# A change to a kernel

A Trainium2 kernel in raw Bass. Each change is traced through the code before it is run; then its result is given, and at the end why.

## The inputs

From the reference program:

~~~python
kernel_name = 'mk_adaln_ffn_d2_seqx_r8_7aae25'
~~~

The reference program's inputs, by name, type and shape:

~~~text
x: float32 [32, 32, 512]
condB_codebook: float32 [32]
itok_B_0_23: int32 [32]
L0_cond_weight: float32 [512, 512]
L0_cond_scale_log: float32 [512, 4, 1]
L0_cond_lora_A: float32 [64, 512]
L0_cond_lora_B: float32 [512, 64]
L0_ffn_weight_q4: int32 [8192, 16]
L0_ffn_weight_scale: float32 [8192, 1]
L0_ffn_bias: float32 [512]
L1_cond_W: float32 [512, 512]
L1_cond_b: float32 [512]
L1_cond_lora_As: float32 [32, 512, 16]
L1_cond_lora_Bs: float32 [32, 16, 512]
L1_ffn_W_gate: float16 [1792, 512]
L1_ffn_W_up: float16 [1792, 512]
L1_ffn_W_down: float16 [512, 1792]
~~~

## The kernel

This version passes the check below. Parts that the changes do not touch are left out, as marked.

~~~python
from contextlib import ExitStack
import concourse.bass as bass
from concourse import mybir
F32 = mybir.dt.float32
F32R = mybir.dt.float32r
F16 = mybir.dt.float16
BF16 = mybir.dt.bfloat16
I32 = mybir.dt.int32
ALU = mybir.AluOpType
ACT = mybir.ActivationFunctionType
AX_X = mybir.AxisListType.X
P = 128
T = 1024
D = 512
KT = D // P
NH = 2
N = T // NH
CODES = 32
CG = 4
RANK0 = 64
LORA0 = 32.0 / 64.0
GRP = 32
WARM_START = 5
WARM_MORE = 2
TINY = 1e-8
LIMIT = 3.4028234663852886e38
BEYOND = 64.0
R1 = 16
LORA1 = 32.0 / 16.0
SLOTS = 32
B = 32
TB = T // B
GB = P // R1
NG = B // GB
TG = GB * TB
M = 1792
MT = M // P
LAST_SLOT = 2
C_ID = 0
C_TRI = C_ID + P
C_IOTA = C_TRI + CODES
C_OWN = C_IOTA + CODES
C_BM = C_OWN + CODES
C_N = C_BM + TG
FIXED = 5
LOW, HIGH = slice(0, 2), slice(2, 4)
RING_LOW = ((0, LOW), (1, LOW), (0, HIGH), (1, HIGH), (0, LOW))
MORE_LOW, MORE_HIGH = (1, LOW), (0, HIGH)
RING_HIGH = ((1, HIGH), (0, LOW), (1, LOW), (0, HIGH), (1, HIGH))
MORE_MAX = CODES - 1 - FIXED
def build_program(nc, a, out):
    ctx = ExitStack()
    with ctx:
        def sb(name, shape, dt, stack=ctx):
            return stack.enter_context(nc.sbuf_tensor(name, shape, dt))
        def sem(name):
            return ctx.enter_context(nc.semaphore(name))
        con = sb("con", [P, C_N], F32)
        ones = sb("ones", [CODES, P], F32)
        codes_in = sb("codes_in", [1, CODES + 1], F32)
# ... lines 61 to 85 left out
        bias0 = sb("bias0", [P, KT], F32)
        bias1 = sb("bias1", [P, KT], F32)
        slot = sb("slot", [P, NG + 1], I32)
        slots = sb("slots", [1, B], I32)
        spare = sb("spare", [CODES, 2], F32)
        row16 = sb("row16", [P, NG], I32)
        row = sb("row", [P, NG], I32)
        x = sb("x", [P, KT, T], F32)
        wg_raw = sb("wg_raw", [P, KT, M], F16)
        wu_raw = sb("wu_raw", [P, KT, M], F16)
        w1_hi = sb("w1_hi", [P, KT, D], F32R)
        w1_lo = sb("w1_lo", [P, KT, D], F32R)
        ad_m = sb("ad_m", [P, 2 * TG], F32)
        ad_mhi = sb("ad_mhi", [P, 2 * TG], F32R)
        ad_mlo = sb("ad_mlo", [P, 2 * TG], F32R)
        def zone(name, size, *uses):
            got = []
            for use in uses:
                with ExitStack() as part:
                    got.append([sb(n, s, d, part) for n, s, d in use])
            sb(name, [P, size], F32)
            return got
        (w2t_hi, w2t_lo), (bd_hi, bd_lo) = zone(
            "zone_w2t", 2 * KT * D,
            [("w2t_hi", [P, KT - 1, D], F32R), ("w2t_lo", [P, KT - 1, D], F32R)],
            [("bd_hi", [P, NG, D], F32R), ("bd_lo", [P, NG, D], F32R)])
        (above,), (w01_hi, w01_lo), (ad_hi, ad_lo) = zone(
            "zone_above", 2 * KT * D,
            [("above", [P, 2, KT, D], F32R)],
            [("w01_hi", [P, KT, D], F32R), ("w01_lo", [P, KT, D], F32R)],
            [("ad_hi", [P, KT, D], F32R), ("ad_lo", [P, KT, D], F32R)])
        (w0, q, w2t, dsb), (w01,), (wc_hi, wc_lo, wd_raw), (gu_w, d_w) = zone(
            "zone_l0", 4 * KT * D,
            [("w0", [P, KT, D], F32), ("q", [P, KT, D], F32), ("w2t", [P, KT, D], F32), ("dsb", [P, KT, D], F32)],
            [("w01", [P, KT, D], F32)],
            [("wc_hi", [P, KT, D], F32R), ("wc_lo", [P, KT, D], F32R), ("wd_raw", [P, MT, D], F16)],
            [("gu_w", [P, 2, 2, KT, P], F32R), ("d_w", [P, 3, D], F32R)])
        (lora, idle, _, q4, s2, lev), (x_hi, x_lo), (c_hi, c_lo) = zone(
            "zone_x", 2 * KT * T,
            [("lora", [P, 2 * D], F32), ("idle", [P, N], BF16),
             ("beside_x_hi", [P, KT * T - 2 * D - N // 2], F32),
             ("q4", [P, 2, D], I32), ("s2", [P, 2, D], F32), ("lev", [P, KT, D], I32)],
            [("x_hi", [P, KT, T], F32R), ("x_lo", [P, KT, T], F32R)],
            [("c_hi", [P, KT, T], F32R), ("c_lo", [P, KT, T], F32R)])
        ((w1_raw, ad_raw, bd_raw), (x1_hi, x1_lo), (h, h_hi, h_lo, gact)) = zone(
            "zone_x1", 2 * KT * T,
            [("w1_raw", [P, KT, D], F32), ("ad_raw", [P, B, KT * R1], F32), ("bd_raw", [P, NG, D], F32)],
            [("x1_hi", [P, KT, T], F32R), ("x1_lo", [P, KT, T], F32R)],
            [("h", [P, 2, N], F32), ("h_hi", [P, 3, N], F32R), ("h_lo", [P, 3, N], F32R),
             ("gact", [P, 2, N], F32)])
        bank = [ctx.enter_context(nc.psum_tensor(f"bank{i}", [P, N], F32)) for i in range(8)]
        acc, delta, wc = bank[0:4], bank[4:8], bank[4:8]
        codes_in_ready, con_in, slog_in, lora_in, q4_in, s2_in = (sem(n) for n in (
            "codes_in_ready", "con_in", "slog_in", "lora_in", "q4_in", "s2_in"))
        w0_in = [sem(f"w0_in{i}") for i in range(KT)]
        x_in = [sem(f"x_in{i}") for i in range(KT)]
        w1_in, slot_in, bias_in, gate_up_in, down_in = (sem(n) for n in (
            "w1_in", "slot_in", "bias_in", "gate_up_in", "down_in"))
        ad_in, ad_late_in, slots_in, mask_in = sem("ad_in"), sem("ad_late_in"), sem("slots_in"), sem("mask_in")
        bd_in = [sem(f"bd_in{i}") for i in range(NG)]
        stored = sem("stored")
        names = ("tiny", "ones_set", "idle_set", "codes_made", "code_read", "sum_done", "last_done", "scale_made",
                 "rscale_made", "code0_made", "base_made", "delta_made", "dsb_made", "q_sum", "q_made", "first_scaled", "above_first", "above_low", "above_high",
                 "diag_made", "diag_act", "diag_first", "lora_padded", "low_used", "high_used", "place_made", "jump_made",
                 "levels", "w2t_made", "coded_made", "quant", "w01_hi_made", "w01_lo_made", "w2t_hi_made",
                 "w2t_lo_made", "row_made", "x_hi_made", "x_lo_made", "w1_hi_made", "w1_lo_made", "bd_hi_made",
                 "bd_lo_made", "ad_hi_made", "ad_lo_made", "wc_done", "wc_hi_made", "wc_lo_made", "x1_done",
                 "x1_made", "x1_hi_made", "x1_lo_made", "low_done", "ad_m_made", "ad_mhi_made", "ad_mlo_made",
                 "c_done", "c_hi_made", "c_lo_made", "gu_w_made", "d_w_made", "gate_done", "up_done",
                 "gact_made", "h_made", "h_hi_made", "h_lo_made", "down_done", "out_made", "jump_read",
                 "jump_hi_made", "jump_lo_made", "more_made", "rank_made", "more_low", "more_high")
        s = {n: sem(n) for n in names}
        block = ctx.enter_context(nc.Block())
        @block.sync
        def _(sp):
            sp.dma_start(codes_in[0:1, 0:CODES], a["codebook"]).then_inc(codes_in_ready, 16)
            sp.dma_start(lora[0:RANK0, :], a["lora"]).then_inc(lora_in, 16)
            for t in range(KT):
                sp.dma_start(w0[:, t, :], a["w0"][t]).then_inc(w0_in[t], 16)
            sp.dma_start(q4[:, :, :], a["q4"].rearrange("(w p) n -> p w n", p=P)).then_inc(q4_in, 16)
            for w in range(2):
                src = a["s2"][w * 8:(w + 1) * 8, :].unsqueeze(1).to_broadcast([8, 16, D])
                sp.dma_start(s2[:, w, :], src).then_inc(s2_in, 16)
            sp.dma_start(slots[:, :], a["slots"]).then_inc(slots_in, 16)
# ... lines 170 to 172 left out
            sp.dma_start(slot[:, :], a["slot"]).then_inc(slot_in, 16)
            sp.dma_start(con[:, C_BM:C_N], a["con"][:, C_BM:C_N]).then_inc(mask_in, 16)
            sp.dma_start(bias0[:, :], a["bias0"]).then_inc(bias_in, 16)
            sp.dma_start(bias1[:, :], a["bias1"]).then_inc(bias_in, 16)
            sp.wait_ge(slots_in, 16)
            for b in range(B // 2):
                slot_of = sp.value_load(slots[0:1, b:b + 1], min_val=0, max_val=SLOTS - 1)
                sp.dma_start(ad_raw[:, b, :], a["lora1_a"][bass.ds(slot_of, 1), :, :].rearrange("o p n -> (o p) n")
                             ).then_inc(ad_in, 16)
            sp.dma_start(wg_raw[:, :, :], a["wg"].rearrange("(k p) m -> p k m", p=P)).then_inc(gate_up_in, 16)
            sp.dma_start(wu_raw[:, :, :], a["wu"].rearrange("(k p) m -> p k m", p=P)).then_inc(gate_up_in, 16)
            sp.wait_ge(s["wc_done"], KT)
            sp.dma_start(wd_raw[:, :, :], a["wd"].rearrange("(t p) n -> p t n", p=P)).then_inc(down_in, 16)
            for m in range(KT):
# ... lines 187 to 193 left out
        def _(pool):
            pool.memset(lora[RANK0:P, :], 0.0).then_inc(s["lora_padded"], 1)
            pool.wait_ge(s["lora_padded"], 1)
            def first_of_loop(i, src, col):
                pool.tensor_scalar(diag[:, i, :], con[:, C_ID:C_ID + P], src[:, col:col + 1], None, ALU.mult
                                   ).then_inc(s["diag_made"], 1)
# ... lines 200 to 211 left out
            pool.wait_ge(slot_in, 16)
            pool.tensor_scalar(row16[:, :], slot[:, 0:NG], float(R1), 0.0, ALU.mult, ALU.add).then_inc(s["row_made"], 1)
            pool.wait_ge(s["row_made"], 1)
            pool.tensor_tensor(row[:, :], row16[:, :], slot[:, NG:NG + 1].to_broadcast([P, NG]), ALU.add
                               ).then_inc(s["row_made"], 1)
            pool.wait_ge(s["row_made"], 2)
            for g in range(NG):
                pool.indirect_dma_start(bd_raw[:, g, :], None, a["lora1_b"],
                                        bass.IndirectOffsetOnAxis(ap=row[:, g:g + 1], axis=0)).then_inc(bd_in[g], 16)
        @block.scalar
        def _(act):
            act.dma_start(slog[:, :], a["slog"]).then_inc(slog_in, 16)
            act.dma_start(con[:, 0:C_BM], a["con"][:, 0:C_BM]).then_inc(con_in, 16)
            act.wait_ge(s["ones_set"], 1)
            act.activation(spare[:, 0:1], ones[:, 0:1], ACT.Exp)
            act.wait_ge(slog_in, 16)
            act.activation(scale[:, :], slog[:, :], ACT.Exp).then_inc(s["scale_made"], 1)
            def diagonal_part(i, col):
                src, at = (jump, col + CODES) if i == 0 else (jump_lo, col)
                act.activation(diag[:, i, :], con[:, C_ID:C_ID + P], ACT.Copy,
                               scale=src[:, bass.ds(at, 1)]).then_inc(s["diag_made"], 1)
            def diagonal(e):
                act.wait_ge(s["high_used"], e - 3)
                diagonal_part(0, e)
                diagonal_part(1, e)
            def fixed_part(e, i, src, col):
                act.activation(diag_fixed[:, e, i, :], con[:, C_ID:C_ID + P], ACT.Copy, scale=src[:, col:col + 1]
                               ).then_inc(s["diag_act"], 1)
            def first_part(i, src, col):
                act.activation(diag_fixed[:, 0, i, :], con[:, C_ID:C_ID + P], ACT.Copy, scale=src[:, col:col + 1]
                               ).then_inc(s["diag_first"], 1)
            def lora_scaled(t):
                act.wait_ge(s["q_sum"], t + 1)
                act.activation(dsb[:, t, :], delta[t][:, :], ACT.Copy, scale=LORA0).then_inc(s["dsb_made"], 1)
            def first_scaled(g):
                at = slice(g * P, (g + 1) * P)
                return act.activation(q[:, 0, at], q[:, 0, at], ACT.Copy, scale=rscale[:, g:g + 1])
            def by_scale(t):
                act.wait_ge(s["q_sum"], t + 1)
                for g in range(CG):
                    at = slice(g * P, (g + 1) * P)
                    ins = act.activation(q[:, t, at], q[:, t, at], ACT.Copy, scale=rscale[:, t * CG + g:t * CG + g + 1])
                ins.then_inc(s["q_made"], 1)
            act.wait_ge(s["scale_made"], 1)
            act.wait_ge(s["code0_made"], 1)
            act.activation(base0[:, :], scale[:, :], ACT.Copy, scale=code0[:, 0:1]).then_inc(s["base_made"], 1)
            act.wait_ge(s["rscale_made"], 1)
            act.wait_ge(s["q_sum"], 1)
# ... lines 260 to 263 left out
            steps = slice(CODES, 2 * CODES)
            act.activation(jump_hi[:, :], bank[1][:, steps], ACT.Copy, scale=rpeak[:, 0:1]).then_inc(s["jump_hi_made"], 1)
            act.activation(jump[:, steps], bank[1][:, steps], ACT.Copy, scale=rpeak[:, 0:1]).then_inc(s["jump_read"], 1)
            act.activation(jump[:, 0:CODES], bank[1][:, 0:CODES], ACT.Copy, scale=rhalf[:, 0:1]
                           ).then_inc(s["jump_read"], 1)
# ... lines 269 to 285 left out
            def w2t_high(t):
                act.wait_ge(s["w2t_made"], t + 1)
                act.activation(w2t_hi[:, t - 1, :], w2t[:, t, :], ACT.Copy).then_inc(s["w2t_hi_made"], 1)
            def coded(t):
                if t < 2:
                    act.wait_ge(s["more_low"], more + 1)
                else:
                    act.wait_ge(s["high_used"], more + (2 + FIXED))
                for g in range(CG):
                    at, col = slice(g * P, (g + 1) * P), slice(t * CG + g, t * CG + g + 1)
                    ins = act.activation(w01[:, t, at], acc[t][:, at], ACT.Identity, bias=base0[:, col],
                                         scale=scale[:, col])
                ins.then_inc(s["coded_made"], 1)
            def w01_high(t):
                act.wait_ge(s["quant"], t + 1)
                act.activation(w01_hi[:, t, :], w01[:, t, :], ACT.Copy).then_inc(s["w01_hi_made"], 1)
            def x_high(n, k):
                act.wait_ge(x_in[k], 16)
                act.activation(x_hi[:, k, n * N:(n + 1) * N], x[:, k, n * N:(n + 1) * N], ACT.Copy
                               ).then_inc(s["x_hi_made"], 1)
            def w1_high(k):
                act.activation(w1_hi[:, k, :], w1_raw[:, k, :], ACT.Copy).then_inc(s["w1_hi_made"], 1)
            act.wait_ge(s["base_made"], 1)
            coded(0)
# ... lines 310 to 321 left out
            for k in range(KT):
                act.wait_ge(s["wc_done"], k + 1)
                act.wait_ge(s["w01_lo_made"], KT - 1)
                act.activation(wc_hi[:, k, :], wc[k][:, :], ACT.Copy, scale=2.0 / 15.0).then_inc(s["wc_hi_made"], 1)
            for k in range(KT):
                x_high(1, k)
            act.wait_ge(w1_in, 16)
            for k in range(KT):
                w1_high(k)
            for k in range(KT):
                if k == 0:
                    act.wait_ge(ad_in, 16 * (B // 2))
                    act.wait_ge(ad_late_in, 16 * (B // 2))
                act.activation(ad_hi[:, k, :].rearrange("p (b r) -> p b r", r=R1), ad_raw[:, :, k * R1:(k + 1) * R1],
                               ACT.Copy).then_inc(s["ad_hi_made"], 1)
            for g in range(NG):
                act.wait_ge(bd_in[g], 16)
                act.activation(bd_hi[:, g, :], bd_raw[:, g, :], ACT.Copy).then_inc(s["bd_hi_made"], 1)
            act.activation(spare[:, 1:2], ones[:, 0:1], ACT.Silu)
            act.wait_ge(s["w1_lo_made"], KT)
            act.wait_ge(s["ad_lo_made"], KT)
            act.wait_ge(s["bd_lo_made"], NG)
            def x1_high(i):
                n, m = i // KT, i % KT
                act.wait_ge(s["x1_made"], i + 1)
                act.activation(x1_hi[:, m, n * N:(n + 1) * N], x[:, m, n * N:(n + 1) * N], ACT.Copy
                               ).then_inc(s["x1_hi_made"], 1)
            def low_high(n):
                act.wait_ge(s["ad_m_made"], n + 1)
                if n:
                    act.wait_ge(s["c_done"], KT)
                act.activation(ad_mhi[:, :], ad_m[:, :], ACT.Copy).then_inc(s["ad_mhi_made"], 1)
            def c_high(i):
                n, m = i // KT, i % KT
                act.wait_ge(s["c_done"], i + 1)
                act.activation(c_hi[:, m, n * N:(n + 1) * N], bank[KT * n + m][:, :], ACT.Identity,
                               bias=bias1[:, m:m + 1]).then_inc(s["c_hi_made"], 1)
            for i in range(NH * KT):
                x1_high(i)
            low_high(0)
            act.wait_ge(bias_in, 32)
            for m in range(KT):
                c_high(m)
            low_high(1)
            act.wait_ge(gate_up_in, 32)
            def gate_weights(u, parity, col, first=False):
                if not first:
                    act.wait_ge(s["gate_done"], u - 1)
                act.activation(gu_w[:, parity, 0, :, :], wg_raw[:, :, bass.ds(col, P)], ACT.Copy
                               ).then_inc(s["gu_w_made"], 1)
            def up_weights(u, parity, col, first=False):
                if not first:
                    act.wait_ge(s["up_done"], u - 1)
                act.activation(gu_w[:, parity, 1, :, :], wu_raw[:, :, bass.ds(col, P)], ACT.Copy
                               ).then_inc(s["gu_w_made"], 1)
            for u in range(2):
                gate_weights(u, u, u * P, True)
                up_weights(u, u, u * P, True)
            for m in range(KT, 2 * KT):
                c_high(m)
            def hidden_last(u, parity):
                act.wait_ge(s["gate_done"], u + 1)
                act.wait_ge(s["h_made"], u - 1)
                act.activation(gact[:, parity, :], bank[2 * parity][:, :], ACT.Silu).then_inc(s["gact_made"], 1)
                act.wait_ge(s["h_made"], u + 1)
                act.activation(h_hi[:, LAST_SLOT, :], h[:, parity, :], ACT.Copy).then_inc(s["h_hi_made"], 1)
            def hidden(u, col2, parity, more=True):
                act.wait_ge(s["gate_done"], u + 1)
                if not (isinstance(u, int) and u < 2):
                    act.wait_ge(s["h_made"], u - 1)
                act.activation(gact[:, parity, :], bank[2 * parity][:, :], ACT.Silu).then_inc(s["gact_made"], 1)
# ... lines 393 to 395 left out
                if not (isinstance(u, int) and u < 2):
                    act.wait_ge(s["down_done"], u - 1)
                act.activation(h_hi[:, parity, :], h[:, parity, :], ACT.Copy).then_inc(s["h_hi_made"], 1)
                if more:
                    up_weights(u + 2, parity, col2)
            act.wait_ge(s["c_done"], 2 * KT)
            for n in range(NH):
                base = n * MT
# ... lines 404 to 414 left out
        def _(dve):
            steps = [0]
            def mark(ins):
                steps[0] += 1
                ins.then_inc(s["tiny"], 1)
                return steps[0]
            def after(number):
                dve.wait_ge(s["tiny"], number)
            def link(ins):
                after(mark(ins))
# ... lines 425 to 450 left out
            while d:
# ... lines 452 to 456 left out
                elif d == CODES // 16:
                    after(rpeak_made)
                    dve.tensor_scalar(code0[:, :], halved[:, 0:1], rpeak[:, 0:1], None, ALU.mult).then_inc(s["code0_made"], 1)
                else:
                    dve.wait_ge(s["scale_made"], 1)
# ... lines 462 to 467 left out
                d //= 2
            def diagonal_sum(col, i, src, mask):
                return dve.scalar_tensor_tensor(out=pick[:, i, :], in0=src[0:CODES, :], scalar=1.0,
                                                in1=con[0:CODES, mask:mask + CODES], op0=ALU.mult, op1=ALU.mult,
                                                accum_out=col[:, :])
# ... lines 473 to 487 left out
            def add_lora(t):
                dve.wait_ge(w0_in[t], 16)
                dve.wait_ge(s["delta_made"], t + 1)
                dve.scalar_tensor_tensor(out=q[:, t, :], in0=delta[t][:, :], scalar=LORA0, in1=w0[:, t, :],
                                         op0=ALU.mult, op1=ALU.add).then_inc(s["q_sum"], 1)
            def levels(high):
                w = lev[:, high:KT:2, :]
                if high:
                    dve.tensor_scalar(w, q4[:, :, :], 4, 15, ALU.logical_shift_right, ALU.bitwise_and
                                      ).then_inc(s["levels"], 1)
                else:
                    dve.tensor_scalar(w, q4[:, :, :], 15, None, ALU.bitwise_and).then_inc(s["levels"], 1)
            def compare_first(t):
                parity, place_of = RING_LOW[0]
                dve.tensor_scalar(above[:, parity, place_of.start + t, :], q[:, t, :], jump[:, 0:1], None, ALU.is_gt
                                  ).then_inc(s["above_first"], 1)
            def compare_low(e):
                parity, place_of = RING_LOW[e]
                if e >= 4:
                    dve.wait_ge(s["low_used"], e - 3)
                dve.tensor_scalar(above[:, parity, place_of, :], q[:, LOW, :], jump[:, e:e + 1], None, ALU.is_gt
                                  ).then_inc(s["above_low"], 1)
            def compare_high(e):
                parity, place_of = RING_HIGH[e]
                if e == 0:
                    dve.wait_ge(s["low_used"], 4)
                elif e == 1:
                    dve.wait_ge(s["low_used"], 5)
                elif e == 2:
                    dve.wait_ge(s["more_low"], more + 1)
                else:
                    dve.wait_ge(s["high_used"], more + (e - 1))
                dve.tensor_scalar(above[:, parity, place_of, :], q[:, HIGH, :], jump[:, e:e + 1], None, ALU.is_gt
                                  ).then_inc(s["above_high"], 1)
            def compare_more(e):
# ... lines 523 to 530 left out
                for i in range(2):
                    dve.wait_ge(s["q_made"], i + 1)
                    dve.tensor_scalar(above[:, parity, place_of.start + i, :], q[:, 2 + i, :], jump[:, bass.ds(e, 1)],
                                      None, ALU.is_gt).then_inc(s["more_high"], 1)
            def scaled(t):
                tile = q[:, t, :].rearrange("p (g n) -> p g n", g=CG)
                dve.wait_ge(s["q_sum"], t + 1)
                return mark(dve.tensor_tensor(
                    tile, tile, rscale[:, t * CG:(t + 1) * CG].unsqueeze(2).to_broadcast([P, CG, P]), ALU.mult))
# ... lines 540 to 547 left out
            def dequantised(t):
                dve.scalar_tensor_tensor(out=w2t[:, t, :], in0=lev[:, t, :], scalar=-7.5, in1=s2[:, t // 2, :],
                                         op0=ALU.add, op1=ALU.mult).then_inc(s["w2t_made"], 1)
            def w2t_low(t):
                dve.wait_ge(s["w2t_hi_made"], t)
                dve.tensor_tensor(w2t_lo[:, t - 1, :], w2t[:, t, :], w2t_hi[:, t - 1, :].bitcast(F32), ALU.subtract
                                  ).then_inc(s["w2t_lo_made"], 1)
            dve.wait_ge(s["jump_read"], 2)
            after(second_scaled)
# ... lines 557 to 569 left out
            def w01_low(t):
                dve.wait_ge(s["w01_hi_made"], t)
                dve.tensor_tensor(w01_lo[:, t, :], w01[:, t, :], w01_hi[:, t, :].bitcast(F32), ALU.subtract
                                  ).then_inc(s["w01_lo_made"], 1)
            def with_lora(t):
                dve.wait_ge(s["coded_made"], t + 1)
                dve.wait_ge(s["dsb_made"], t + 1)
                dve.tensor_tensor(w01[:, t, :], w01[:, t, :], dsb[:, t, :], ALU.add).then_inc(s["quant"], 1)
            def x_low(n, k):
                at = slice(n * N, (n + 1) * N)
                dve.wait_ge(s["x_hi_made"], n * KT + k + 1)
                dve.tensor_tensor(x_lo[:, k, at], x[:, k, at], x_hi[:, k, at].bitcast(F32), ALU.subtract
                                  ).then_inc(s["x_lo_made"], 1)
            compare_high(0)
            dve.wait_ge(q4_in, 16)
# ... lines 585 to 610 left out
            for k in range(KT):
                dve.wait_ge(s["wc_hi_made"], k + 1)
                if k == 0:
                    dve.wait_ge(s["quant"], KT)
                dve.scalar_tensor_tensor(out=wc_lo[:, k, :], in0=wc[k][:, :], scalar=2.0 / 15.0,
                                         in1=wc_hi[:, k, :].bitcast(F32), op0=ALU.mult, op1=ALU.subtract
                                         ).then_inc(s["wc_lo_made"], 1)
            for k in range(KT):
                x_low(1, k)
            for k in range(KT):
                dve.wait_ge(s["w1_hi_made"], k + 1)
                dve.tensor_tensor(w1_lo[:, k, :], w1_raw[:, k, :], w1_hi[:, k, :].bitcast(F32), ALU.subtract
                                  ).then_inc(s["w1_lo_made"], 1)
            for k in range(KT):
                dve.wait_ge(s["ad_hi_made"], k + 1)
                dve.tensor_tensor(ad_lo[:, k, :].rearrange("p (b r) -> p b r", r=R1), ad_raw[:, :, k * R1:(k + 1) * R1],
                                  ad_hi[:, k, :].bitcast(F32).rearrange("p (b r) -> p b r", r=R1), ALU.subtract
                                  ).then_inc(s["ad_lo_made"], 1)
            for g in range(NG):
                dve.wait_ge(s["bd_hi_made"], g + 1)
                dve.tensor_tensor(bd_lo[:, g, :], bd_raw[:, g, :], bd_hi[:, g, :].bitcast(F32), ALU.subtract
                                  ).then_inc(s["bd_lo_made"], 1)
            def x1_sum(i):
                n, m = i // KT, i % KT
                at = x[:, m, n * N:(n + 1) * N]
                dve.wait_ge(s["x1_done"], i + 1)
                dve.scalar_tensor_tensor(out=at, in0=bank[KT * n + m][:, :], scalar=bias0[:, m:m + 1], in1=at,
                                         op0=ALU.add, op1=ALU.add).then_inc(s["x1_made"], 1)
            def x1_low(i):
                n, m = i // KT, i % KT
                dve.wait_ge(s["x1_hi_made"], i + 1)
                dve.tensor_tensor(x1_lo[:, m, n * N:(n + 1) * N], x[:, m, n * N:(n + 1) * N],
                                  x1_hi[:, m, n * N:(n + 1) * N].bitcast(F32), ALU.subtract).then_inc(s["x1_lo_made"], 1)
            def low_mask(n):
                dve.wait_ge(mask_in, 16)
                dve.wait_ge(s["low_done"], n + 1)
                if n:
                    dve.wait_ge(s["ad_mlo_made"], 1)
                mask = con[:, C_BM:C_BM + TG].unsqueeze(1).to_broadcast([P, 2, TG])
                dve.tensor_tensor(ad_m[:, :].rearrange("p (g t) -> p g t", g=2),
                                  bank[KT * n + 3][:, :].rearrange("p (g t) -> p g t", g=2), mask, ALU.mult
                                  ).then_inc(s["ad_m_made"], 1)
                dve.wait_ge(s["ad_mhi_made"], n + 1)
                dve.tensor_tensor(ad_mlo[:, :], ad_m[:, :], ad_mhi[:, :].bitcast(F32), ALU.subtract
                                  ).then_inc(s["ad_mlo_made"], 1)
            def c_low(i):
                n, m = i // KT, i % KT
                dve.wait_ge(s["c_hi_made"], i + 1)
                dve.scalar_tensor_tensor(out=c_lo[:, m, n * N:(n + 1) * N], in0=bank[KT * n + m][:, :],
                                         scalar=bias1[:, m:m + 1], in1=c_hi[:, m, n * N:(n + 1) * N].bitcast(F32),
                                         op0=ALU.add, op1=ALU.subtract).then_inc(s["c_lo_made"], 1)
            dve.wait_ge(bias_in, 32)
            for n in range(NH):
                for i in range(n * KT, (n + 1) * KT):
                    x1_sum(i)
                    if i % KT:
                        x1_low(i - 1)
# ... lines 668 to 672 left out
            def down_weights(u, parity, t):
                if not (isinstance(u, int) and u < 2):
                    dve.wait_ge(s["down_done"], u - 1)
                dve.tensor_copy(d_w[:, parity, :].unsqueeze(1), wd_raw[:, bass.ds(t, 1), :]).then_inc(s["d_w_made"], 1)
            for m in range(KT, 2 * KT):
                c_low(m)
            dve.wait_ge(down_in, 16)
            dve.wait_ge(s["c_done"], 2 * KT)
            def hidden(u, t, parity):
                dve.wait_ge(s["gact_made"], u + 1)
                dve.wait_ge(s["up_done"], u + 1)
                if not (isinstance(u, int) and u < 2):
                    dve.wait_ge(s["h_lo_made"], u - 1)
                dve.tensor_tensor(h[:, parity, :], gact[:, parity, :], bank[2 * parity + 1][:, :], ALU.mult
                                  ).then_inc(s["h_made"], 1)
                down_weights(u, parity, t)
                dve.wait_ge(s["h_hi_made"], u + 1)
                dve.tensor_tensor(h_lo[:, parity, :], h[:, parity, :], h_hi[:, parity, :].bitcast(F32), ALU.subtract
                                  ).then_inc(s["h_lo_made"], 1)
            def hidden_last(u, t, parity):
                dve.tensor_copy(d_w[:, LAST_SLOT, :].unsqueeze(1), wd_raw[:, bass.ds(t, 1), :]).then_inc(s["d_w_made"], 1)
                dve.wait_ge(s["gact_made"], u + 1)
                dve.wait_ge(s["up_done"], u + 1)
                dve.wait_ge(s["h_lo_made"], u - 1)
                dve.tensor_tensor(h[:, parity, :], gact[:, parity, :], bank[2 * parity + 1][:, :], ALU.mult
                                  ).then_inc(s["h_made"], 1)
                dve.wait_ge(s["h_hi_made"], u + 1)
                dve.tensor_tensor(h_lo[:, LAST_SLOT, :], h[:, parity, :], h_hi[:, LAST_SLOT, :].bitcast(F32), ALU.subtract
                                  ).then_inc(s["h_lo_made"], 1)
            def out_sum_last():
                for m in range(KT):
                    dve.wait_ge(s["last_done"], m + 1)
                    dve.tensor_tensor(x[:, m, N:T], bank[KT + m][:, :], x[:, m, N:T], ALU.add).then_inc(s["out_made"], 1)
            def out_sum(n):
                for m in range(KT):
                    at = x[:, m, n * N:(n + 1) * N]
                    if m < KT - 1:
                        dve.wait_ge(s["sum_done"], (KT - 1) * n + m + 1)
                    else:
                        dve.wait_ge(s["down_done"], (n + 1) * MT)
                    dve.tensor_tensor(at, bank[KT + m][:, :], at, ALU.add).then_inc(s["out_made"], 1)
# ... lines 714 to 727 left out
        def _(pe):
            def keep_warm(count):
                one = nc.const_aps.tensor(1.0, [P, N], BF16)
                for _ in range(count):
                    pe.matmul(bank[0][:, :], one[:, 0:P], one[:, :], start=True, stop=True)
# ... lines 733 to 738 left out
            keep_warm(WARM_MORE)
            pe.matmul(bank[0][:, :], idle[:, 0:P], idle[:, :], start=True, stop=True).then_inc(s["more_low"], 1)
            pe.wait_ge(s["code_read"], 1)
            for i in range(2):
                pe.matmul(acc[2 + i][:, :], idle[:, 0:P], idle[:, :], start=True, stop=False, skip_group_check=True
                          ).then_inc(s["high_used"], 1)
            def lora_product(t):
                pe.matmul(delta[t][:, :], lora[:, D + t * P:D + (t + 1) * P], lora[:, 0:D], start=True, stop=True
                          ).then_inc(s["delta_made"], 1)
# ... lines 748 to 756 left out
            def add_first(t):
                pe.wait_ge(s["above_first"], 2 - t)
                parity, place_of = RING_LOW[0]
                for part in range(2):
                    pe.wait_ge(s["diag_first"], part + 1)
                    mm = pe.matmul(acc[t][:, :], diag_fixed[:, 0, part, :], above[:, parity, place_of.start + t, :],
                                   start=(part == 0), stop=False, skip_group_check=True)
                return mm
            def add_fixed(e, tiles, ring, used):
                for part in range(2):
                    if e == 0:
                        pe.wait_ge(s["diag_first"], part + 1)
                    else:
                        pe.wait_ge(s["diag_act"], 2 * (e - 1) + part + 1)
                    parity, place_of = ring[e]
                    for i, t in enumerate(tiles):
                        mm = pe.matmul(acc[t][:, :], diag_fixed[:, e, part, :], above[:, parity, place_of.start + i, :],
                                       start=False, stop=False, skip_group_check=True)
                mm.then_inc(s[used], 1)
            def add_part(t, where):
                parity, place_of = where
                for part in range(2):
                    mm = pe.matmul(acc[t][:, :], diag[:, part, :], above[:, parity, place_of.start + t % 2, :],
                                   start=False, stop=False, skip_group_check=True)
                return mm
            def add_more(e):
                pe.wait_ge(s["diag_made"], 2 * e - 8)
                pe.wait_ge(s["above_low"], e)
                add_part(0, MORE_LOW)
                add_part(1, MORE_LOW).then_inc(s["more_low"], 1)
                pe.wait_ge(s["more_high"], 2 * e - 9)
                add_part(2, MORE_HIGH)
                pe.wait_ge(s["more_high"], 2 * e - 8)
                add_part(3, MORE_HIGH).then_inc(s["high_used"], 1)
# ... lines 791 to 801 left out
            for e in range(FIXED):
                pe.wait_ge(s["above_high"], e + 1)
                add_fixed(e, (2, 3), RING_HIGH, "high_used")
            def three(dst, w_hi, w_lo, v_hi, v_lo, start, stop):
                pe.matmul(dst, w_hi, v_hi, start=start, stop=False)
                pe.matmul(dst, w_hi, v_lo, start=False, stop=False)
                return pe.matmul(dst, w_lo, v_hi, start=False, stop=stop)
            for t in range(KT):
# ... lines 810 to 813 left out
                else:
                    pe.wait_ge(s["w2t_lo_made"], t)
                    pe.wait_ge(s["w01_lo_made"], t)
                for k in range(KT):
                    at = slice(k * P, (k + 1) * P)
                    if t == 0:
                        pe.matmul(wc[k][:, :], w01[:, 0, at], w2t[:, 0, :], start=True, stop=False)
                    else:
                        mm = three(wc[k][:, :], w01_hi[:, t, at], w01_lo[:, t, at],
                                   w2t_hi[:, t - 1, :], w2t_lo[:, t - 1, :], False, t == KT - 1)
                    if t == KT - 1:
                        mm.then_inc(s["wc_done"], 1)
            for k in range(KT):
                pe.wait_ge(s["wc_hi_made"], k + 1)
                pe.wait_ge(s["wc_lo_made"], k + 1)
                pe.wait_ge(s["x_lo_made"], k + 1)
                for m in range(KT):
                    mm = three(bank[m][:, :], wc_hi[:, k, m * P:(m + 1) * P], wc_lo[:, k, m * P:(m + 1) * P],
                               x_hi[:, k, 0:N], x_lo[:, k, 0:N], k == 0, k == KT - 1)
                    if k == KT - 1:
                        mm.then_inc(s["x1_done"], 1)
            for m in range(KT):
                for k in range(KT):
                    pe.wait_ge(s["x_lo_made"], KT + k + 1)
                    mm = three(bank[KT + m][:, :], wc_hi[:, k, m * P:(m + 1) * P], wc_lo[:, k, m * P:(m + 1) * P],
                               x_hi[:, k, N:T], x_lo[:, k, N:T], k == 0, k == KT - 1)
                mm.then_inc(s["x1_done"], 1)
            for n in range(NH):
                pe.wait_ge(s["x1_lo_made"], (n + 1) * KT)
                for gg in range(2):
                    g = 2 * n + gg
                    for k in range(KT):
                        mm = three(bank[KT * n + 3][:, gg * TG:(gg + 1) * TG], ad_hi[:, k, g * P:(g + 1) * P],
                                   ad_lo[:, k, g * P:(g + 1) * P], x1_hi[:, k, g * TG:(g + 1) * TG],
                                   x1_lo[:, k, g * TG:(g + 1) * TG], k == 0, k == KT - 1)
                mm.then_inc(s["low_done"], 1)
                for m in range(KT):
                    if m == KT - 1:
                        pe.wait_ge(s["ad_m_made"], n + 1)
                    for k in range(KT):
                        three(bank[KT * n + m][:, :], w1_hi[:, k, m * P:(m + 1) * P], w1_lo[:, k, m * P:(m + 1) * P],
                              x1_hi[:, k, n * N:(n + 1) * N], x1_lo[:, k, n * N:(n + 1) * N], k == 0, False)
                    pe.wait_ge(s["ad_mlo_made"], n + 1)
                    for gg in range(2):
                        g = 2 * n + gg
                        mm = three(bank[KT * n + m][:, gg * TG:(gg + 1) * TG], bd_hi[:, g, m * P:(m + 1) * P],
                                   bd_lo[:, g, m * P:(m + 1) * P], ad_mhi[:, gg * TG:(gg + 1) * TG],
                                   ad_mlo[:, gg * TG:(gg + 1) * TG], False, gg == 1)
                    mm.then_inc(s["c_done"], 1)
            def gate_up(u, parity, n):
                tok = slice(n * N, (n + 1) * N)
                for part in range(2):
                    pe.wait_ge(s["gu_w_made"], 2 * u + part + 1)
                    if not (isinstance(u, int) and u < 2):
                        if part == 0:
                            pe.wait_ge(s["h_made"], u - 1)
                    for k in range(KT):
                        w = gu_w[:, parity, part, k, :]
                        pe.matmul(bank[2 * parity + part][:, :], w, c_hi[:, k, tok], start=(k == 0), stop=False)
                        mm = pe.matmul(bank[2 * parity + part][:, :], w, c_lo[:, k, tok], start=False,
                                       stop=(k == KT - 1))
                    mm.then_inc(s["up_done" if part else "gate_done"], 1)
            def down_part(m, slot):
                w = d_w[:, slot, m * P:(m + 1) * P]
                pe.matmul(bank[KT + m][:, :], w, h_hi[:, slot, :], start=False, stop=False, skip_group_check=True)
                return pe.matmul(bank[KT + m][:, :], w, h_lo[:, slot, :], start=False, stop=(slot == LAST_SLOT),
                                 skip_group_check=True)
            def down_last(u):
                for number in (u, u + 1):
                    pe.wait_ge(s["d_w_made"], number)
                    pe.wait_ge(s["h_hi_made"], number)
                    pe.wait_ge(s["h_lo_made"], number)
                    if number == u:
                        down_part(0, 0)
                        down_part(1, 0)
                for m in range(KT):
                    if m >= 2:
                        down_part(m, 0)
                    down_part(m, LAST_SLOT).then_inc(s["last_done"], 1)
            def down(u, parity, first=False, last=False):
                pe.wait_ge(s["d_w_made"], u + 1)
                pe.wait_ge(s["h_hi_made"], u + 1)
                pe.wait_ge(s["h_lo_made"], u + 1)
                for m in range(KT):
# ... lines 898 to 902 left out
                    if last and m < KT - 1:
                        mm.then_inc(s["sum_done"], 1)
                mm.then_inc(s["down_done"], 1)
            for n in range(NH):
                base = n * MT
# ... lines 908 to 911 left out
                if n:
                    pe.wait_ge(s["out_made"], KT)
                else:
                    pe.wait_ge(s["c_lo_made"], 2 * KT)
                down(base, 0, first=True)
                with pe.Fori(1, MT // 2 - n) as i:
                    gate_up(base + 2 * i, 0, n)
                    down(base + 2 * i - 1, 1)
                    gate_up(base + 2 * i + 1, 1, n)
                    down(base + 2 * i, 0)
                if n == 0:
                    gate_up(base + MT, 0, n + 1)
                    down(base + MT - 1, 1, last=True)
                else:
                    gate_up(base + MT - 2, 0, n)
                    gate_up(base + MT - 1, 1, n)
                    down(base + MT - 3, 1)
                    down_last(base + MT - 1)
def host_constants(np):
    con = np.zeros((P, C_N), np.float32)
    con[:, C_ID:C_ID + P] = np.eye(P)
    rows, toks = np.arange(P)[:, None], np.arange(TG)[None, :]
    con[:, C_BM:C_BM + TG] = np.where(rows // R1 == toks // TB, LORA1, 0.0)
    tri = np.tril(np.ones((CODES, CODES - 1)))
    con[:CODES, C_TRI:C_TRI + CODES - 1] = tri
    con[:CODES, C_OWN:C_OWN + CODES - 1] = tri - BEYOND * np.eye(CODES, CODES - 1)
    con[:CODES, C_OWN + CODES - 1] = BEYOND
    con[:, C_IOTA:C_IOTA + CODES] = np.arange(1, CODES + 1)
    return con
def kernel(**inputs):
    import numpy as np
    import concourse.bacc as bacc
    from concourse import mybir as mb
    from concourse.bass_utils import run_bass_kernel_spmd as run
    v = {k: np.asarray(x) for k, x in inputs.items()}
    arrays = {
        "codebook": v["condB_codebook"].reshape(1, CODES),
        "slog": v["L0_cond_scale_log"].reshape(2, P, 2, CG).transpose(1, 0, 2, 3).reshape(P, KT * CG),
        "lora": np.concatenate([v["L0_cond_lora_A"], v["L0_cond_lora_B"].reshape(2, P, 2, RANK0).transpose(
            3, 0, 2, 1).reshape(RANK0, D)], axis=1),
        "con": host_constants(np),
        "w0": v["L0_cond_weight"].reshape(2, P, 2, D).transpose(0, 2, 1, 3).reshape(KT, P, D),
        "slot": np.concatenate([np.repeat(v["itok_B_0_23"], R1).reshape(NG, P).T,
                                (np.arange(P, dtype=np.int32) % R1)[:, None]], axis=1),
        "q4": v["L0_ffn_weight_q4"].reshape(D, D // 2).T,
        "s2": v["L0_ffn_weight_scale"].reshape(D, D // GRP).T,
# ... lines 958 to 970 left out
    aps = {k: nc.dram_tensor("in_" + k, x.shape, mb.dt.from_np(x.dtype), kind="ExternalInput").ap()
           for k, x in arrays.items()}
    out = nc.dram_tensor("out_t", (D, T), mb.dt.float32, kind="ExternalOutput").ap()
# ... lines 974 to 977 left out
~~~

## The check

Each version is built for the chip and then run in the instruction-level simulator with its race detector on. The run must end, and the outputs must be finite and agree with the reference within bounds. A version can fail by a data race, a semaphore race, a deadlock, NaN or inf, wrong values, a read of memory that it has not written, or a refusal by the build. The simulator fills memory that was never written with NaN and refuses most reads of bytes that still belong to an earlier tile. The race detector takes semaphore waits and drains, with what follows from them, as order. Queue order serves between TensorE's matmuls and transposes, except in the row-tile case below; on another engine it does not order a compute instruction's write after an earlier compute instruction's read, whatever the distance. It also counts as data races, when nothing orders them, two engines on one PSUM bank and 32-partition quadrant, reads included; two matmuls from different row tiles of one tiling mode into one bank and quadrant; and two Pool instructions in which different Q7 cores both read or both write the same 16 partitions, the cores being counted from each operand's start partition. A wait on an engine's compute instruction covers its earlier compute instructions. Most reads of SBUF or PSUM bytes last written under another tensor's name are refused, padding included.

## Change 1, to the kernel above

~~~diff
--- before.py
+++ after.py
@@ -33,15 +33,19 @@
 GB = P // R1
 NG = B // GB
 TG = GB * TB
+HB = GB // 2
+HR = HB * R1
+HT = HB * TB
 M = 1792
 MT = M // P
 LAST_SLOT = 2
+HALVES = ((1, 0), (3, 2), (0, 1), (2, 3))
 C_ID = 0
 C_TRI = C_ID + P
 C_IOTA = C_TRI + CODES
 C_OWN = C_IOTA + CODES
 C_BM = C_OWN + CODES
-C_N = C_BM + TG
+C_N = C_BM + HT
 FIXED = 5
 LOW, HIGH = slice(0, 2), slice(2, 4)
 RING_LOW = ((0, LOW), (1, LOW), (0, HIGH), (1, HIGH), (0, LOW))
@@ -95,9 +99,7 @@
         wu_raw = sb("wu_raw", [P, KT, M], F16)
         w1_hi = sb("w1_hi", [P, KT, D], F32R)
         w1_lo = sb("w1_lo", [P, KT, D], F32R)
-        ad_m = sb("ad_m", [P, 2 * TG], F32)
-        ad_mhi = sb("ad_mhi", [P, 2 * TG], F32R)
-        ad_mlo = sb("ad_mlo", [P, 2 * TG], F32R)
+        ad_m = sb("ad_m", [P, 2 * HT], F32)
         def zone(name, size, *uses):
             got = []
             for use in uses:
@@ -105,15 +107,15 @@
                     got.append([sb(n, s, d, part) for n, s, d in use])
             sb(name, [P, size], F32)
             return got
-        (w2t_hi, w2t_lo), (bd_hi, bd_lo) = zone(
+        (w2t_hi, w2t_lo), (bd,) = zone(
             "zone_w2t", 2 * KT * D,
             [("w2t_hi", [P, KT - 1, D], F32R), ("w2t_lo", [P, KT - 1, D], F32R)],
-            [("bd_hi", [P, NG, D], F32R), ("bd_lo", [P, NG, D], F32R)])
-        (above,), (w01_hi, w01_lo), (ad_hi, ad_lo) = zone(
+            [("bd", [P, NG, D], F32)])
+        (above,), (w01_hi, w01_lo), (ad,) = zone(
             "zone_above", 2 * KT * D,
             [("above", [P, 2, KT, D], F32R)],
             [("w01_hi", [P, KT, D], F32R), ("w01_lo", [P, KT, D], F32R)],
-            [("ad_hi", [P, KT, D], F32R), ("ad_lo", [P, KT, D], F32R)])
+            [("ad", [P, KT, D], F32)])
         (w0, q, w2t, dsb), (w01,), (wc_hi, wc_lo, wd_raw), (gu_w, d_w) = zone(
             "zone_l0", 4 * KT * D,
             [("w0", [P, KT, D], F32), ("q", [P, KT, D], F32), ("w2t", [P, KT, D], F32), ("dsb", [P, KT, D], F32)],
@@ -148,9 +150,9 @@
                  "rscale_made", "code0_made", "base_made", "delta_made", "dsb_made", "q_sum", "q_made", "first_scaled", "above_first", "above_low", "above_high",
                  "diag_made", "diag_act", "diag_first", "lora_padded", "low_used", "high_used", "place_made", "jump_made",
                  "levels", "w2t_made", "coded_made", "quant", "w01_hi_made", "w01_lo_made", "w2t_hi_made",
-                 "w2t_lo_made", "row_made", "x_hi_made", "x_lo_made", "w1_hi_made", "w1_lo_made", "bd_hi_made",
-                 "bd_lo_made", "ad_hi_made", "ad_lo_made", "wc_done", "wc_hi_made", "wc_lo_made", "x1_done",
-                 "x1_made", "x1_hi_made", "x1_lo_made", "low_done", "ad_m_made", "ad_mhi_made", "ad_mlo_made",
+                 "w2t_lo_made", "row_made", "x_hi_made", "x_lo_made", "w1_hi_made", "w1_lo_made", "bd_made",
+                 "ad_made", "wc_done", "wc_hi_made", "wc_lo_made", "x1_done",
+                 "x1_made", "x1_hi_made", "x1_lo_made", "low_done", "ad_m_made", "half_added",
                  "c_done", "c_hi_made", "c_lo_made", "gu_w_made", "d_w_made", "gate_done", "up_done",
                  "gact_made", "h_made", "h_hi_made", "h_lo_made", "down_done", "out_made", "jump_read",
                  "jump_hi_made", "jump_lo_made", "more_made", "rank_made", "more_low", "more_high")
@@ -332,25 +334,20 @@
                 if k == 0:
                     act.wait_ge(ad_in, 16 * (B // 2))
                     act.wait_ge(ad_late_in, 16 * (B // 2))
-                act.activation(ad_hi[:, k, :].rearrange("p (b r) -> p b r", r=R1), ad_raw[:, :, k * R1:(k + 1) * R1],
-                               ACT.Copy).then_inc(s["ad_hi_made"], 1)
+                act.activation(ad[:, k, :].rearrange("p (b r) -> p b r", r=R1), ad_raw[:, :, k * R1:(k + 1) * R1],
+                               ACT.Copy).then_inc(s["ad_made"], 1)
             for g in range(NG):
                 act.wait_ge(bd_in[g], 16)
-                act.activation(bd_hi[:, g, :], bd_raw[:, g, :], ACT.Copy).then_inc(s["bd_hi_made"], 1)
+                act.activation(bd[:, g, :], bd_raw[:, g, :], ACT.Copy).then_inc(s["bd_made"], 1)
             act.activation(spare[:, 1:2], ones[:, 0:1], ACT.Silu)
             act.wait_ge(s["w1_lo_made"], KT)
-            act.wait_ge(s["ad_lo_made"], KT)
-            act.wait_ge(s["bd_lo_made"], NG)
+            act.wait_ge(s["ad_made"], KT)
+            act.wait_ge(s["bd_made"], NG)
             def x1_high(i):
                 n, m = i // KT, i % KT
                 act.wait_ge(s["x1_made"], i + 1)
                 act.activation(x1_hi[:, m, n * N:(n + 1) * N], x[:, m, n * N:(n + 1) * N], ACT.Copy
                                ).then_inc(s["x1_hi_made"], 1)
-            def low_high(n):
-                act.wait_ge(s["ad_m_made"], n + 1)
-                if n:
-                    act.wait_ge(s["c_done"], KT)
-                act.activation(ad_mhi[:, :], ad_m[:, :], ACT.Copy).then_inc(s["ad_mhi_made"], 1)
             def c_high(i):
                 n, m = i // KT, i % KT
                 act.wait_ge(s["c_done"], i + 1)
@@ -358,11 +355,9 @@
                                bias=bias1[:, m:m + 1]).then_inc(s["c_hi_made"], 1)
             for i in range(NH * KT):
                 x1_high(i)
-            low_high(0)
             act.wait_ge(bias_in, 32)
             for m in range(KT):
                 c_high(m)
-            low_high(1)
             act.wait_ge(gate_up_in, 32)
             def gate_weights(u, parity, col, first=False):
                 if not first:
@@ -621,15 +616,6 @@
                 dve.wait_ge(s["w1_hi_made"], k + 1)
                 dve.tensor_tensor(w1_lo[:, k, :], w1_raw[:, k, :], w1_hi[:, k, :].bitcast(F32), ALU.subtract
                                   ).then_inc(s["w1_lo_made"], 1)
-            for k in range(KT):
-                dve.wait_ge(s["ad_hi_made"], k + 1)
-                dve.tensor_tensor(ad_lo[:, k, :].rearrange("p (b r) -> p b r", r=R1), ad_raw[:, :, k * R1:(k + 1) * R1],
-                                  ad_hi[:, k, :].bitcast(F32).rearrange("p (b r) -> p b r", r=R1), ALU.subtract
-                                  ).then_inc(s["ad_lo_made"], 1)
-            for g in range(NG):
-                dve.wait_ge(s["bd_hi_made"], g + 1)
-                dve.tensor_tensor(bd_lo[:, g, :], bd_raw[:, g, :], bd_hi[:, g, :].bitcast(F32), ALU.subtract
-                                  ).then_inc(s["bd_lo_made"], 1)
             def x1_sum(i):
                 n, m = i // KT, i % KT
                 at = x[:, m, n * N:(n + 1) * N]
@@ -644,15 +630,10 @@
             def low_mask(n):
                 dve.wait_ge(mask_in, 16)
                 dve.wait_ge(s["low_done"], n + 1)
-                if n:
-                    dve.wait_ge(s["ad_mlo_made"], 1)
-                mask = con[:, C_BM:C_BM + TG].unsqueeze(1).to_broadcast([P, 2, TG])
+                mask = con[:, C_BM:C_BM + HT].unsqueeze(1).to_broadcast([P, 2, HT])
                 dve.tensor_tensor(ad_m[:, :].rearrange("p (g t) -> p g t", g=2),
-                                  bank[KT * n + 3][:, :].rearrange("p (g t) -> p g t", g=2), mask, ALU.mult
+                                  bank[KT * n + 3][:, 0:2 * HT].rearrange("p (g t) -> p g t", g=2), mask, ALU.mult
                                   ).then_inc(s["ad_m_made"], 1)
-                dve.wait_ge(s["ad_mhi_made"], n + 1)
-                dve.tensor_tensor(ad_mlo[:, :], ad_m[:, :], ad_mhi[:, :].bitcast(F32), ALU.subtract
-                                  ).then_inc(s["ad_mlo_made"], 1)
             def c_low(i):
                 n, m = i // KT, i % KT
                 dve.wait_ge(s["c_hi_made"], i + 1)
@@ -839,27 +820,36 @@
                                x_hi[:, k, N:T], x_lo[:, k, N:T], k == 0, k == KT - 1)
                 mm.then_inc(s["x1_done"], 1)
             for n in range(NH):
-                pe.wait_ge(s["x1_lo_made"], (n + 1) * KT)
+                pe.wait_ge(s["x1_made"], (n + 1) * KT)
+                pe.wait_ge(s["ad_made"], KT)
                 for gg in range(2):
                     g = 2 * n + gg
                     for k in range(KT):
-                        mm = three(bank[KT * n + 3][:, gg * TG:(gg + 1) * TG], ad_hi[:, k, g * P:(g + 1) * P],
-                                   ad_lo[:, k, g * P:(g + 1) * P], x1_hi[:, k, g * TG:(g + 1) * TG],
-                                   x1_lo[:, k, g * TG:(g + 1) * TG], k == 0, k == KT - 1)
+                        for h in range(2):
+                            rows, tok = slice(h * HR, (h + 1) * HR), n * N + gg * TG + h * HT
+                            mm = pe.matmul(bank[KT * n + 3][rows, gg * HT:(gg + 1) * HT],
+                                           ad[:, k, g * P + h * HR:g * P + (h + 1) * HR], x[:, k, tok:tok + HT],
+                                           start=(k == 0), stop=(k == KT - 1))
                 mm.then_inc(s["low_done"], 1)
+                pe.wait_ge(s["x1_lo_made"], (n + 1) * KT)
                 for m in range(KT):
                     if m == KT - 1:
                         pe.wait_ge(s["ad_m_made"], n + 1)
                     for k in range(KT):
                         three(bank[KT * n + m][:, :], w1_hi[:, k, m * P:(m + 1) * P], w1_lo[:, k, m * P:(m + 1) * P],
                               x1_hi[:, k, n * N:(n + 1) * N], x1_lo[:, k, n * N:(n + 1) * N], k == 0, False)
-                    pe.wait_ge(s["ad_mlo_made"], n + 1)
+                pe.wait_ge(s["bd_made"], NG)
+                for i, places in enumerate(HALVES):
+                    if i >= 2:
+                        pe.wait_ge(s["half_added"], 4 * n + 2 * (i - 1))
                     for gg in range(2):
                         g = 2 * n + gg
-                        mm = three(bank[KT * n + m][:, gg * TG:(gg + 1) * TG], bd_hi[:, g, m * P:(m + 1) * P],
-                                   bd_lo[:, g, m * P:(m + 1) * P], ad_mhi[:, gg * TG:(gg + 1) * TG],
-                                   ad_mlo[:, gg * TG:(gg + 1) * TG], False, gg == 1)
-                    mm.then_inc(s["c_done"], 1)
+                        for h in range(2):
+                            m, rows, tok = places[h], slice(h * HR, (h + 1) * HR), gg * TG + h * HT
+                            mm = pe.matmul(bank[KT * n + m][:, tok:tok + HT], bd[rows, g, m * P:(m + 1) * P],
+                                           ad_m[rows, gg * HT:(gg + 1) * HT], start=False, stop=(i >= 2 and gg == 1))
+                            if gg == 1:
+                                mm.then_inc(s["c_done" if i >= 2 else "half_added"], 1)
             def gate_up(u, parity, n):
                 tok = slice(n * N, (n + 1) * N)
                 for part in range(2):
@@ -930,8 +920,8 @@
 def host_constants(np):
     con = np.zeros((P, C_N), np.float32)
     con[:, C_ID:C_ID + P] = np.eye(P)
-    rows, toks = np.arange(P)[:, None], np.arange(TG)[None, :]
-    con[:, C_BM:C_BM + TG] = np.where(rows // R1 == toks // TB, LORA1, 0.0)
+    rows, toks = np.arange(P)[:, None] % HR, np.arange(HT)[None, :]
+    con[:, C_BM:C_BM + HT] = np.where(rows // R1 == toks // TB, LORA1, 0.0)
     tri = np.tril(np.ones((CODES, CODES - 1)))
     con[:CODES, C_TRI:C_TRI + CODES - 1] = tri
     con[:CODES, C_OWN:C_OWN + CODES - 1] = tri - BEYOND * np.eye(CODES, CODES - 1)
~~~

### Trace

1. The diff, hunk by hunk.
- Constants: HB=4, HR=64, HT=128; `HALVES`; `C_N = C_BM + HT`.
- `ad_m` shrinks to [P, 256]; `ad_mhi` and `ad_mlo` go.
- Zones: `bd` replaces `bd_hi`/`bd_lo`, and `ad` replaces `ad_hi`/`ad_lo`, both F32.
- Semaphores: six names go; `bd_made`, `ad_made`, `half_added` come.
- ScalarE: writes `ad` and `bd`; its gate before `x1_high` changes; `low_high` goes.
- VectorE: the `ad_lo` and `bd_lo` loops go; `low_mask` loses two waits and the split.
- TensorE: low product in column halves on `bank[KT*n+3]`; the bd product in row halves over four banks.
- Host: the mask has 128 columns.

2. Indices. Column `g*P + h*HR` of `ad[:, k, :]` is adapter block b = 8g+4h. Tokens begin at `n*N + gg*TG + h*HT` = 256g+128h = 32b, which agrees. For g=3, h=1: column 448, b=28, token 896. The mask row for partition 64h+16j+r is `% 64`, so block j passes tokens 32j..32j+31 with LORA1. `low_mask` reads `[:, 0:256]` of the bank, exactly gg*128..+128 for both gg. Column `tok = gg*256 + h*128` in the second product is the same token within its half. The layout is right.

3. Who writes `ad` and `bd` before they are read, and over what? ScalarE writes all 32×16 columns of each k into `ad`, and all four g of `bd`. TensorE waits `ad_made` KT and `bd_made` NG. The older tenants `above`, `w01_hi`, `w2t_hi`, `w2t_lo` were read by matmuls up to those ended by `wc_done`, for which ScalarE waited in its `wc_hi` loop; VectorE's part is covered since TensorE waited `w01_lo_made` and `w2t_lo_made` first. Names and order hold.

4. The removed VectorE loops carried an order: `x1_hi`/`x1_lo` overlay `w1_raw`, `ad_raw`, `bd_raw`. Is that lost? The only readers left for `ad_raw` and `bd_raw` are ScalarE's copies, and ScalarE now waits `ad_made` KT and `bd_made` NG before `x1_high`; `w1_lo_made` stays. VectorE's `x1_low` waits `x1_hi_made`, which follows that gate.

5. Low product, n=0. TensorE waits `x1_made` 4, so x[0:512] is summed and VectorE's reads of bank 3 are over. h=0 writes partitions 0-63, h=1 writes 64-127, with K=128 and M=64. Does the interleaved `start` of h=1 spoil h=0's open group? The Trainium skill's PSUM page puts the cleared region at bank × quadrants written; 0-1 and 2-3 are separate. gg=1's start comes after gg=0 has stopped and clears bits only, not data. Operands are plain F32, starting on partition 0 in SBUF and 0 or 64 in PSUM, which are legal tile positions.

6. `low_done` goes up on gg=1, k=3, h=1, the last matmul. VectorE waits 1 and writes `ad_m`; TensorE waits `ad_m_made` 1 before m=3's start overwrites bank 3. The main matmuls wait `x1_lo_made` 4, now after the low product. Each trip of m opens its own bank with start at k=0 and leaves it open over 512 columns, so every later `start=False` adds.

7. `ad_m` is now read by TensorE in n=0 and rewritten by `low_mask(1)`, which dropped its wait. Is that a write after read without order? `low_mask(1)` waits `low_done` 2, incremented by an n=1 matmul behind all n=0 readers. The TensorE page says matmuls start and end in program order, and the check lets a wait cover earlier instructions. It closes.

8. Row halves: K=64 at partition 0 or 64, two row tiles. Banks for n=0: i=0: h0→1, h1→0; i=1: h0→3, h1→2; i=2: h0→0, h1→1; i=3: h0→2, h1→3. Inside i=0 and i=1 no bank is shared between tiles. `half_added` rises on gg=1 for each h: 2 after i=0, 4 after i=1. At i=2 the wait is 0+2, at i=3 it is 4; for n=1, 6 and 8. So bank 0 moves from tile 64 to tile 0 only after i=0 is complete.

9. Can the wait for 2 be met by i=1's increment before i=0's h1? That would need matmuls to end out of order across row tiles. The TensorE page reports ends monotone in program order even for packed tiles. The same answers `c_done`: increments come in order m=0,1 (i=2), then 2,3 (i=3), matching `c_high`'s i+1. Each bank by then has both halves: bank 0 has tokens 128-255 and 384-511 from i=0, and 0-127 and 256-383 from i=2. All 512 columns get their term once.

10. Full-array matmuls precede the half tiles in the same banks, as m=0's 128-row group before i=0's h1. That is another tiling mode, so the listed row-tile conflict does not name it; both tiles overlap the full array's rows. Mixing F32R and F32 in one accumulation also occurs for `wc`, where `w01`/`w2t` start and `three` adds; the PSUM accumulation is fp32 in either case.

11. Deadlock? ScalarE: eight `x1_high`, then `c_high`(0..3). VectorE's x1 sums for n=1 need nothing from `c_high` in the printed lines; the VectorE lines that call `low_mask` are left out. TensorE's wait on `half_added` needs only its own earlier matmuls. `h` and `rows` are local to TensorE's function, which has no printed use of the tensor `h`.

12. Later overlays: `gact` and `h` over x1 wait `c_done` 8, reached only after i=3's h1 of n=1. `x` is rewritten by `out_sum` after `sum_done`, far behind the low product. Values: plain fp32 products replace three-term splits and do not lose accuracy.

13. Nothing found leads to a failure. The riskiest new access is bank 0 and bank 1 crossing row tiles at i=2, closed by `pe.wait_ge(s["half_added"], 4 * n + 2 * (i - 1))`. What doubt remains is how the detector orders increments from the two row tiles, a semaphore or data race if it distrusts queue order there. The forecast is a pass.

Verdict before the run: it passes the check (chance of passing: 77 in 100).

### Result

The version passed the check. It also gave the right result on a Trainium2 chip.

## Why change 1 passed

A near version failed with a data race:

~~~text
PsumBankConflict: PSUM bank conflict (core 0): PE WRITE(bank0) and the earlier PE WRITE(bank0) both use PSUM bank 0, partitions 0-31, and nothing orders them: the earlier instruction is PE instruction #268 and engine PE is only synchronized with PE instructions through #216. PSUM collision: two Tensor Engine matmuls from different row tiles (stationary operands at SBUF partitions 64 and 0, tiling mode 64x128) write the same PSUM bank quadrant (partitions 0-127 and 0-127) without ordering. The PE array runs different row tiles of one tiling mode concurrently; on trn2 this is NRT error 1004 (PSUM_COLLISION) at 4 or more fp32 columns per matmul and silently wrong sums at 1-2 columns.
[cut]
~~~

From that version to this one:

~~~diff
--- before.py
+++ after.py
@@ -40,5 +40,5 @@
 MT = M // P
 LAST_SLOT = 2
-HALVES = (((1, 0), False), ((3, 2), False), ((0, 1), True), ((2, 3), True))
+HALVES = ((1, 0), (3, 2), (0, 1), (2, 3))
 C_ID = 0
 C_TRI = C_ID + P
@@ -153,5 +153,5 @@
                  "w2t_lo_made", "row_made", "x_hi_made", "x_lo_made", "w1_hi_made", "w1_lo_made", "bd_made",
                  "ad_made", "wc_done", "wc_hi_made", "wc_lo_made", "x1_done",
-                 "x1_made", "x1_hi_made", "x1_lo_made", "low_done", "ad_m_made",
+                 "x1_made", "x1_hi_made", "x1_lo_made", "low_done", "ad_m_made", "half_added",
                  "c_done", "c_hi_made", "c_lo_made", "gu_w_made", "d_w_made", "gate_done", "up_done",
                  "gact_made", "h_made", "h_hi_made", "h_lo_made", "down_done", "out_made", "jump_read",
@@ -840,5 +840,7 @@
                               x1_hi[:, k, n * N:(n + 1) * N], x1_lo[:, k, n * N:(n + 1) * N], k == 0, False)
                 pe.wait_ge(s["bd_made"], NG)
-                for places, last in HALVES:
+                for i, places in enumerate(HALVES):
+                    if i >= 2:
+                        pe.wait_ge(s["half_added"], 4 * n + 2 * (i - 1))
                     for gg in range(2):
                         g = 2 * n + gg
@@ -846,8 +848,7 @@
                             m, rows, tok = places[h], slice(h * HR, (h + 1) * HR), gg * TG + h * HT
                             mm = pe.matmul(bank[KT * n + m][:, tok:tok + HT], bd[rows, g, m * P:(m + 1) * P],
-                                           ad_m[rows, gg * HT:(gg + 1) * HT], start=False, stop=last and gg == 1,
-                                           skip_group_check=True)
-                            if last and gg == 1:
-                                mm.then_inc(s["c_done"], 1)
+                                           ad_m[rows, gg * HT:(gg + 1) * HT], start=False, stop=(i >= 2 and gg == 1))
+                            if gg == 1:
+                                mm.then_inc(s["c_done" if i >= 2 else "half_added"], 1)
             def gate_up(u, parity, n):
                 tok = slice(n * N, (n + 1) * N)
~~~

The riskiest place is a PSUM bank passing from one row tile to the other. At i=0 `HALVES` sends h=1 (`bd` rows 64-127) to bank 0 and h=0 to bank 1; at i=2 the two are swapped. Banks 3 and 2 are swapped likewise between i=1 and i=3, and banks 4-7 repeat this for n=1.

The rule comes from the check and the message; the Trainium skill's PSUM page agrees: different row tiles of one tiling mode may not write one bank and quadrant without an order, and TensorE queue order does not supply it.

The order comes from `pe.wait_ge(s["half_added"], 4 * n + 2 * (i - 1))`. Each of i=0 and i=1 adds 2, one per h at gg=1, so the waits are 2 and 4 for n=0, 6 and 8 for n=1. Each equals the count once the first pass over that bank pair is done.

The near version had the same swap and no `half_added`. Its run named two PE writes to bank 0, stationary operands at partitions 64 and 0, mode 64x128, with PE synchronized only through #216 and the earlier write #268. That fits i=0's h=1 and i=2's h=0 for n=0 (the message does not name the gg trips).

Inside one i the two tiles use different banks. The low product splits columns, and its halves write different quadrants.

The trace in hindsight. The forecast was right, and by the right cause. Step 8 decided it: it listed the bank and tile of each i and counted the waits 2, 4, 6 and 8. Recounted, the waits, the six removed semaphores, the token ranges and the `c_done` order in step 9 agree with the code.

The VectorE lines that call `low_mask` are not printed, as step 11 says, so that part rested on unprinted code. The doubt in step 13, whether increments from two row tiles are trusted as order, is settled for the detector by the pass; the right result on the chip agrees with it.

To carry over. To carry over: when partial-K matmuls on two row tiles of one tiling mode accumulate into the same PSUM bank and quadrant in turn, check that TensorE drains, or waits on a semaphore raised by the first tile's last matmul there, by a later one, or by an engine after it has waited for one of these, before the other tile writes, and count such a wait for every outer trip.
